# A change to a kernel

A Trainium2 kernel in Tile for eight cores. Each change is traced through the code before it is run; then its result is given, and at the end why.

## The inputs

From the reference program:

~~~python
kernel_name = 'mk_seq_preln_d1_jaxref_r8_90a8a0'
~~~

The reference program's inputs, by name, type and shape, before any split over the cores:

~~~text
L0_attn_hidden_states: bfloat16 [4, 512, 512]
L0_attn_Wq: bfloat16 [4096, 512]
L0_attn_Wk: bfloat16 [1024, 512]
L0_attn_Wv: bfloat16 [1024, 512]
L0_attn_Wo: bfloat16 [512, 4096]
L0_attn_Wg: bfloat16 [4096, 512]
L0_attn_Win: bfloat16 [32, 512]
L0_attn_dt_bias: bfloat16 [32]
L0_attn_A_log_bias: bfloat16 [32]
L0_attn_gnorm_w: bfloat16 [128]
L0_ffn_W: bfloat16 [512, 512]
L0_ffn_b: bfloat16 [512]
L0_ffn_Wq: bfloat16 [256, 512]
L0_ffn_Wk: bfloat16 [256, 512]
L0_ffn_A: bfloat16 [8, 16, 512]
L0_ffn_Bm: bfloat16 [8, 512, 16]
~~~

## The kernel

This version passes the check below.

~~~python
import numpy as np
import concourse.bass as bass
from concourse import mybir
from contextlib import ExitStack
F32 = mybir.dt.float32
BF = mybir.dt.bfloat16
FH = mybir.dt.float16
AF = mybir.ActivationFunctionType
OP = mybir.AluOpType
AX = mybir.AxisListType
GROUPS = [list(range(8))]
RANK = ("core_a", "core_b", "hbm")
NLE = "natural_log_exp_and_others"
def input_shard_spec():
    return {
        "L0_attn_hidden_states": (None, RANK, None),
        "L0_attn_Wq": (RANK, None),
        "L0_attn_Wk": (RANK, None),
        "L0_attn_Wv": (RANK, None),
        "L0_attn_Wg": (RANK, None),
        "L0_attn_Wo": (None, RANK),
        "L0_attn_Win": (RANK, None),
        "L0_attn_dt_bias": (RANK,),
        "L0_attn_A_log_bias": (RANK,),
        "L0_ffn_W": (RANK, None),
        "L0_ffn_Wq": (RANK, None),
        "L0_ffn_Wk": (RANK, None),
        "L0_ffn_A": (RANK, None, None),
        "L0_ffn_Bm": (RANK, None, None),
    }
def _bf16(a):
    import ml_dtypes
    return np.ascontiguousarray(a).astype(ml_dtypes.bfloat16)
def _tables():
    l = np.arange(512, dtype=np.float32)
    inv = (1.0 / 10000.0 ** (np.arange(0, 128, 2, dtype=np.float32) / 128)).astype(np.float32)
    ang = (inv[:, None] * l[None, :]).astype(np.float32)
    cos = np.concatenate([np.cos(ang), np.cos(ang)], 0)
    sin = np.concatenate([-np.sin(ang), np.sin(ang)], 0)
    rope = np.stack([cos, sin], 1).astype(np.float16)
    eye = np.eye(128, dtype=np.float32)
    one = np.ones((128, 128), np.float32)
    tri = np.triu(one)
    low = np.tril(one, -1)
    f32 = np.stack([eye, tri, low, one, -tri], 1)
    bft = _bf16(np.concatenate([eye, one / 128], 1))
    k = np.arange(64)
    j = np.arange(128)
    dl = np.ones((80, 256), np.float16)
    dl[:64, :128] = np.minimum(j, 64)[None, :] == k[:, None] + 1
    dl[:64, 128:] = j[None, :] - 64 == k[:, None]
    dr = np.zeros((80, 4, 128), np.float16)
    dr[:64, :, :64] = np.where(k[:, None] + 1 > k[None, :], -60000.0, 0.0)[:, None, :]
    dr[:64, :, 64:] = np.where(k[:, None] > k[None, :], -60000.0, 0.0)[:, None, :]
    for s in range(2):
        for h in range(4):
            dr[72 + s * 4 + h, h] = 1.0
    dtab = np.concatenate([dl, dr.reshape(80, 512)], 1)
    return rope, f32, bft, eye.astype(np.float16), dtab
def kernel(tc, ins, outs):
    nc = tc.nc
    ins = {k: v[tuple(slice(None) for _ in v.shape)] for k, v in ins.items()}
    E_ = mybir.EngineType
    with tc.manual_schedule(engines={E_.PE, E_.Activation, E_.DVE, E_.SP, E_.Pool}):
        _body(tc, nc, ins, outs[0])
def _body(tc, nc, ins, out):
    x = ins["L0_attn_hidden_states"]
    rope_np, f32_np, bft_np, eyeh_np, dt_np = _tables()
    rope_d = nc.inline_tensor(rope_np, name="ropetab")
    f_d = nc.inline_tensor(f32_np, name="f32tab")
    b_d = nc.inline_tensor(bft_np, name="bftab")
    h_d = nc.inline_tensor(eyeh_np, name="eyeh")
    d_d = nc.inline_tensor(dt_np, name="decaytab")
    def act(o, i, f, **kw):
        return nc.scalar.activation(out=o, in_=i, func=f, **kw)
    tt = nc.vector.tensor_tensor
    mm = nc.tensor.matmul
    NG = dict(skip_group_check=True)
    with ExitStack() as es:
        const = es.enter_context(tc.sbuf_pool(name="const", bufs=1))
        big = es.enter_context(tc.sbuf_pool(name="big", bufs=1))
        work = es.enter_context(tc.sbuf_pool(name="work", bufs=2))
        dram = es.enter_context(tc.tile_pool(name="dram", bufs=1, space=bass.MemoryType.DRAM))
        ps = es.enter_context(tc.psum_pool(name="ps", bufs=1))
        BANKS = {"A": 4, "py": 2, "pm": 2}
        def psum(tag, shape, dt=F32, name="pt"):
            return ps.tile(shape, dt, name=name, tag=tag, bufs=BANKS[tag])
        esA = ExitStack()
        pa = esA.enter_context(tc.sbuf_pool(name="phaseA", bufs=1))
        nc.scalar.preload_act_table_set(NLE)
        xo = [big.tile([128, 512], BF, name=f"xo{p}") for p in range(2)]
        for p in range(2):
            nc.sync.dma_start(out=xo[p][:], in_=x[2 * p : 2 * p + 2].rearrange("b q c -> (b q) c"))
        eyeh = const.tile([128, 128], FH, name="eyeh")
        nc.scalar.dma_start(out=eyeh[:], in_=h_d[:])
        ct = const.tile([128, 256], BF, name="ct")
        nc.sync.dma_start(out=ct[:], in_=b_d[:])
        ident = ct[:, 0:128]
        ones_m = ct[:, 128:256]
        wraw = big.tile([128, 16, 512], BF, name="wraw", tag="E")
        wq, wg, wkv = wraw[:, 0:4, :], wraw[:, 4:8, :], wraw[:, 12:14, :]
        win = pa.tile([4, 512], BF, name="win")
        nc.sync.dma_start(out=wkv[:, 0, :], in_=ins["L0_attn_Wk"])
        nc.sync.dma_start(out=wkv[:, 1, :], in_=ins["L0_attn_Wv"])
        nc.sync.dma_start(out=win[:], in_=ins["L0_attn_Win"])
        nc.sync.dma_start(out=wq, in_=ins["L0_attn_Wq"].rearrange("(t p) c -> p t c", p=128))
        cs = const.tile([128, 2, 512], FH, name="cs")
        nc.sync.dma_start(out=cs[:], in_=rope_d[:])
        sm = const.tile([128, 8], BF, name="sm")
        nc.gpsimd.dma_start(out=sm[:, 0:4], in_=ins["L0_attn_dt_bias"].unsqueeze(0).to_broadcast([128, 4]))
        nc.gpsimd.dma_start(out=sm[:, 4:8], in_=ins["L0_attn_A_log_bias"].unsqueeze(0).to_broadcast([128, 4]))
        gnb = const.tile([128, 1], BF, name="gnb")
        nc.gpsimd.dma_start(out=gnb[:], in_=ins["L0_attn_gnorm_w"].unsqueeze(1))
        ft = const.tile([128, 5, 128], F32, name="ft")
        LW = pa.tile([80, 16, 256], FH, name="LW")
        BD = pa.tile([80, 16, 512], FH, name="BD")
        fa = pa.tile([16, 512], BF, name="fa")
        fb = pa.tile([128, 4, 16], BF, name="fb")
        bias = const.tile([128, 512], BF, name="bias")
        def late_loads():
            q = nc.gpsimd
            wraw2 = pa.tile([128, 8, 512], BF, name="wraw2", tag="xv")
            wo, fl = wraw2[:, 0:4, :], wraw2[:, 4, :]
            q.dma_start(out=wo, in_=ins["L0_attn_Wo"].rearrange("(t p) c -> p t c", p=128))
            q.dma_start(out=fl[0:64], in_=ins["L0_ffn_W"])
            q.dma_start(out=fl[64:96], in_=ins["L0_ffn_Wq"])
            q.dma_start(out=fl[96:128], in_=ins["L0_ffn_Wk"])
            q.dma_start(out=fa[:], in_=ins["L0_ffn_A"].rearrange("e r c -> (e r) c"))
            q.dma_start(out=fb[:], in_=ins["L0_ffn_Bm"].rearrange("e (t p) r -> p (e t) r", p=128))
            q.dma_start(out=bias[:], in_=ins["L0_ffn_b"].unsqueeze(0).to_broadcast([128, 512]))
            return wo, fl
        eps = const.tile([128, 1], F32, name="eps")
        nc.vector.memset(eps[:], 1e-5)
        one1 = const.tile([128, 1], F32, name="one1")
        nc.vector.memset(one1[:], 1.0)
        def ln_stats(src):
            st = work.tile([128, 6], F32, name="st")
            mv = work.tile([128, 2], F32, name="mv")
            nc.vector.bn_stats(out=st[:], in_=src)
            nc.vector.bn_aggr(out=mv[:], in_=st[:])
            lv = work.tile([128, 1], F32, name="lv")
            act(lv[:], mv[:, 1:2], AF.Ln, bias=eps[:, 0:1])
            rs = work.tile([128, 1], F32, name="rs")
            act(rs[:], lv[:], AF.Exp, scale=-0.5)
            return mv, rs
        def ln_apply(src, dst, mv, rs):
            nc.vector.tensor_scalar(
                out=dst, in0=src, scalar1=mv[:, 0:1], scalar2=rs[:, 0:1], op0=OP.subtract, op1=OP.mult
            )
        xnT = [big.tile([128, 8, 512], FH, name=f"xnT{p}", tag=f"xnT{p}") for p in range(2)]
        lns = [ln_stats(xo[p][:]) for p in range(2)]
        snds = []
        for p in range(2):
            xn = work.tile([128, 512], FH, name="xn")
            ln_apply(xo[p][:], xn[:], *lns[p])
            pt = psum("A", [128, 4, 128], FH, name="pxt")
            for kt in range(4):
                nc.tensor.transpose(out=pt[:, kt, :], in_=xn[:, kt * 128 : kt * 128 + 128], identity=eyeh[:])
            snd = work.tile([128, 512], FH, name="snd")
            nc.vector.tensor_copy(out=snd[:], in_=pt[:].rearrange("p a b -> p (a b)"))
            snds.append(snd)
        def bcasts(items):
            with tc.collective(
                replica_groups=GROUPS, shared_outs=[d for d, _, _ in items], sems=len(items)
            ) as cc:
                incs = [
                    cc.remote_dma_broadcast_einops(d, s_, remote_sem=sem, repeat=pat)
                    for (d, s_, pat), sem in zip(items, cc.sems)
                ]
                for (d, _, _), sem, inc in zip(items, cc.sems, incs):
                    cc.wait_inc(sem, inc, acquire=[d])
        bcasts([(xnT[p][:], snds[p][:], "R p f -> S p R f") for p in range(2)])
        nc.gpsimd.dma_start(out=ft[:], in_=f_d[:])
        nc.gpsimd.dma_start(out=LW[:], in_=d_d[:, 0:256].unsqueeze(1).to_broadcast([80, 16, 256]))
        nc.gpsimd.dma_start(out=BD[:], in_=d_d[:, 256:768].unsqueeze(1).to_broadcast([80, 16, 512]))
        nc.gpsimd.dma_start(out=wg, in_=ins["L0_attn_Wg"].rearrange("(t p) c -> p t c", p=128))
        def xT(b, kt):
            o = kt * 128 + (b % 2) * 64
            return xnT[b // 2][:, :, o : o + 64]
        wqT = big.tile([128, 4, 512], BF, name="wqT")
        wgT = big.tile([128, 4, 512], BF, name="wgT")
        wkT = big.tile([128, 4, 128], BF, name="wkT")
        wvT = big.tile([128, 4, 132], BF, name="wvT")
        woT = big.tile([128, 4, 512], BF, name="woT")
        gnw = const.tile([128, 1], F32, name="gnw")
        def tr4(srcs, n=128, rows=128):
            p = psum("A", [n, 4, rows], BF, name="pw")
            for j, s in enumerate(srcs):
                nc.tensor.transpose(out=p[:, j, :], in_=s, identity=ct[0:rows, 0:rows])
            return p
        def kts(s):
            return [s[:, kt * 128 : kt * 128 + 128] for kt in range(4)]
        nc.vector.tensor_copy(out=wkT[:], in_=tr4(kts(wkv[:, 0, :]))[:])
        nc.vector.tensor_copy(out=wvT[:, :, 0:128], in_=tr4(kts(wkv[:, 1, :]))[:])
        nc.vector.tensor_copy(out=wvT[:, :, 128:132], in_=tr4(kts(win[:]), rows=4)[:])
        for kt in range(4):
            p = tr4([wq[:, t, kt * 128 : kt * 128 + 128] for t in range(4)])
            d = wqT[:, kt, :].rearrange("p (a b) -> p a b", a=4)
            if kt % 2:
                nc.vector.tensor_copy(out=d, in_=p[:])
            else:
                nc.scalar.copy(out=d, in_=p[:])
        nc.vector.tensor_copy(out=gnw[:], in_=gnb[:])
        def wg_tr(kt):
            p = tr4([wg[:, t, kt * 128 : kt * 128 + 128] for t in range(4)])
            nc.scalar.copy(out=wgT[:, kt, :].rearrange("p (a b) -> p a b", a=4), in_=p[:])
        def wo_tr(h):
            p = tr4([wo[:, t, h * 128 : h * 128 + 128] for t in range(4)])
            act(woT[:, h, :].rearrange("p (a b) -> p a b", a=4), p[:], AF.Copy, scale=gnw[:, 0:1])
        fs = pa.tile([128, 4, 144], BF, name="fs")
        fbs = pa.tile([16, 512], BF, name="fbs")
        fwT = big.tile([128, 8, 576], BF, name="fwT")
        bmT = big.tile([128, 512], BF, name="bmT")
        def ffn_tr():
            nc.scalar.copy(out=fs[:, :, 0:128], in_=tr4(kts(fl))[:])
            nc.scalar.copy(out=fs[:, :, 128:144], in_=tr4(kts(fa[:]), rows=16)[:])
            nc.scalar.copy(
                out=fbs[:], in_=tr4([fb[:, t, :] for t in range(4)], n=16)[:].rearrange("p a b -> p (a b)")
            )
        qT = big.tile([128, 4, 4, 512], FH, name="qT")
        kT = big.tile([128, 4, 512], FH, name="kT")
        vsb = big.tile([128, 16, 128], BF, name="vsb")
        ktok = big.tile([128, 16, 128], FH, name="ktok")
        dz = const.tile([128, 16, 4], F32, name="dz")
        def mm4(p, lts, b):
            for kt in range(4):
                mm(p, lhsT=lts(kt), rhs=xT(b, kt), start=kt == 0, stop=kt == 3)
        def swap(raw, n):
            swp = pa.tile([128, 4, 512], FH, name="swp", bufs=2)
            nc.sync.dma_start(out=swp[0:64, 0:n], in_=raw[64:128, 0:n])
            nc.sync.dma_start(out=swp[64:128, 0:n], in_=raw[0:64, 0:n])
            return swp
        def rope(dst, raw, swp, n):
            tt(out=dst, in0=raw[:, 0:n], in1=cs[:, 0:1, :].to_broadcast([128, n, 512]), op=OP.mult)
            yield
            tt(out=swp[:, 0:n], in0=swp[:, 0:n], in1=cs[:, 1:2, :].to_broadcast([128, n, 512]), op=OP.mult)
            tt(out=dst, in0=dst, in1=swp[:, 0:n], op=OP.add)
            yield
        def k_proj(pr, raw):
            for b in (2 * pr, 2 * pr + 1):
                p = psum("A", [128, 512], name="pk")
                mm4(p[:], lambda kt: wkT[:, kt, :], b)
                nc.scalar.copy(out=raw[:, b % 2, :], in_=p[:])
        def v_proj(b, xvf):
            for t2 in range(2):
                p = psum("A", [128, 2, 132], name="pv")
                for u in range(2):
                    t = 2 * t2 + u
                    for kt in range(4):
                        mm(
                            p[:, u, :], lhsT=xvf[:, 2 * kt + b % 2, 128 * t : 128 * t + 128], rhs=wvT[:, kt, :],
                            start=kt == 0, stop=kt == 3,
                        )
                c = 4 * b + 2 * t2
                nc.vector.tensor_copy(out=dz[:, c : c + 2, :], in_=p[:, :, 128:132])
                nc.scalar.copy(out=vsb[:, c : c + 2, :], in_=p[:, :, 0:128])
        def k_tok(b):
            p = psum("A", [128, 4, 128], FH, name="pkt")
            for t in range(4):
                nc.tensor.transpose(out=p[:, t, :], in_=kT[:, b, t * 128 : t * 128 + 128], identity=eyeh[:])
            nc.vector.tensor_copy(out=ktok[:, 4 * b : 4 * b + 4, :], in_=p[:])
        ea = const.tile([128, 4], F32, name="ea")
        act(ea[:], sm[:, 4:8], AF.Exp)
        kropes = []
        for pr in range(2):
            raw = pa.tile([128, 4, 512], FH, name="raw", bufs=2)
            xv = pa.tile([128, 8, 8, 64], FH, name="xv")
            xsrc = xnT[pr][:].rearrange("p r (k b q) -> p k b r q", b=2, q=64)
            xdst = xv[:].rearrange("p (k b) r q -> p k b r q", b=2)
            for b2 in range(2):
                nc.vector.tensor_copy(out=xdst[:, :, b2], in_=xsrc[:, :, b2])
            k_proj(pr, raw)
            swp = swap(raw, 2)
            r = rope(kT[:, 2 * pr : 2 * pr + 2, :], raw, swp, 2)
            xvf = xv[:].rearrange("p m r q -> p m (r q)")
            for b in (2 * pr, 2 * pr + 1):
                v_proj(b, xvf)
            next(r)
            kropes.append(r)
        raws = {}
        def q_proj(b, hs):
            if b not in raws:
                raws[b] = pa.tile([128, 4, 512], FH, name="raw", bufs=2)
            for h in hs:
                p = psum("A", [128, 512], name="pq")
                mm4(p[:], lambda kt: wqT[:, kt, h * 128 : h * 128 + 128], b)
                nc.scalar.copy(out=raws[b][:, h, :], in_=p[:])
        gsd = dram.tile([2, 16, 4, 3, 128], FH, name="gsd")
        egd = dram.tile([16, 4, 128], FH, name="egd")
        eG = big.tile([128, 16, 512], FH, name="eG")
        wdec = const.tile([128, 16, 4], F32, name="wdec")
        dec = const.tile([128, 16, 4], F32, name="dec")
        def c64(name):
            return pa.tile([128, 16, 4], F32, name=name)
        def decays():
            z = c64("z")
            tt(out=z[:], in0=dz[:], in1=sm[:, 0:4].unsqueeze(1).to_broadcast([128, 16, 4]), op=OP.add)
            az = c64("az")
            nc.vector.scalar_tensor_tensor(out=az[:], in0=z[:], scalar=-1.0, in1=z[:], op0=OP.mult, op1=OP.min)
            ez = c64("ez")
            act(ez[:], az[:], AF.Exp)
            lz = c64("lz")
            act(lz[:], ez[:], AF.Ln, bias=one1[:, 0:1])
            yield
            dt = c64("dt")
            nc.vector.scalar_tensor_tensor(out=dt[:], in0=z[:], scalar=0.0, in1=lz[:], op0=OP.max, op1=OP.add)
            dtc = c64("dtc")
            nc.vector.tensor_scalar_max(out=dtc[:], in0=dt[:], scalar1=1e-19)
            l3 = pa.tile([128, 2, 64], F32, name="l3")
            act(l3[:], dtc[:].rearrange("p a b -> p (a b)").unsqueeze(1).to_broadcast([128, 2, 64]), AF.Ln)
            g = c64("g")
            nc.vector.scalar_tensor_tensor(
                out=g[:], in0=dt[:], scalar=-1.0, in1=ea[:].unsqueeze(1).to_broadcast([128, 16, 4]),
                op0=OP.mult, op1=OP.mult,
            )
            g3 = pa.tile([128, 2, 64], F32, name="g3")
            nc.vector.tensor_scalar_max(
                out=g3[:], in0=g[:].rearrange("p a b -> p (a b)").unsqueeze(1).to_broadcast([128, 2, 64]), scalar1=-200.0
            )
            yield
            g3f = g3[:].rearrange("p a b -> p (a b)")
            l3f = l3[:].rearrange("p a b -> p (a b)")
            pg = psum("pm", [128, 4, 128], name="pgt")
            pt = pg[:, 3, :].rearrange("p (w a b) -> p w a b", w=2, b=4)
            mm(pg[:, 0, :], lhsT=g3f, rhs=ft[:, 1, :], start=True, stop=True, **NG)
            mm(pg[:, 1, :], lhsT=g3f, rhs=ft[:, 4, :], start=False, stop=False, **NG)
            mm(pg[:, 1, :], lhsT=l3f, rhs=ft[:, 0, :], start=False, stop=True, **NG)
            mm(pg[:, 3, 0:64], lhsT=ft[:, 2, :], rhs=g3[:, 0, :], start=False, stop=True, **NG)
            mm(pg[:, 3, 64:128], lhsT=ft[:, 3, :], rhs=g3[:, 0, :], start=False, stop=True, **NG)
            gs = pa.tile([128, 3, 128], FH, name="gs")
            nc.vector.tensor_copy(out=gs[:, 0:2], in_=pg[:, 0:2, :])
            tt(out=gs[64:128, 0:2], in0=pg[64:128, 0:2, :], in1=gs[64:128, 0:2], op=OP.subtract)
            wd = c64("wd")
            tt(out=wd[:], in0=l3[:, 0, :].rearrange("p (a b) -> p a b", b=4), in1=pt[:, 0], op=OP.add)
            nc.vector.tensor_copy(out=gs[:, 2], in_=gs[:, 1])
            eg = pa.tile([64, 128], FH, name="eg")
            act(eg[:], pg[0:64, 0, :], AF.Exp)
            act(dec[:], pt[:, 1], AF.Exp)
            act(wdec[:], wd[:], AF.Exp)
            nc.sync.dma_start(
                out=gsd[:].rearrange("s c h w i -> (s c h) (w i)"), in_=gs[:].rearrange("p w i -> p (w i)")
            )
            nc.sync.dma_start(out=egd[:].rearrange("c h i -> (c h) i"), in_=eg[:])
            yield
        def decay_loads():
            for s in range(2):
                r = 72 + s * 4
                nc.sync.dma_start(
                    out=LW[r : r + 4], in_=gsd[s, :, :, 1:3, :].rearrange("c h w i -> h c (w i)")
                )
            for h in range(4):
                nc.sync.dma_start(
                    out=BD[64 + 2 * h : 66 + 2 * h, :, h * 128 : h * 128 + 128], in_=gsd[:, :, h, 0, :]
                )
        def load_eG(pr):
            nc.sync.dma_start(
                out=eG[:, 8 * pr : 8 * pr + 8, :].rearrange("p c f -> p (c f)"),
                in_=egd[8 * pr : 8 * pr + 8].rearrange("c h i -> (c h i)").unsqueeze(0).to_broadcast([128, 4096]),
            )
        S = big.tile([128, 4, 3, 512], BF, name="S")
        xss = {}
        def xs_scale(b):
            for n in range(3):
                c = 4 * b + n
                xs = pa.tile([128, 4, 128], BF, name="xs", bufs=4)
                for h in range(4):
                    eng = nc.vector if h < 2 else nc.gpsimd
                    eng.tensor_scalar_mul(out=xs[:, h, :], in0=vsb[:, c, :], scalar1=wdec[:, c, h : h + 1])
                xss[c] = xs
        def states(b, n):
            c = 4 * b + n
            pc = psum("pm", [128, 4, 128], name="pc")
            mm(pc[:], lhsT=ktok[:, c, :], rhs=xss.pop(c)[:], start=True, stop=True)
            if n == 0:
                nc.scalar.copy(out=S[:, b, 0, :], in_=pc[:].rearrange("p a b -> p (a b)"))
            else:
                for h in range(4):
                    hs = slice(h * 128, h * 128 + 128)
                    nc.vector.scalar_tensor_tensor(
                        out=S[:, b, n, hs], in0=S[:, b, n - 1, hs], scalar=dec[:, c, h : h + 1],
                        in1=pc[:, h, :], op0=OP.mult, op1=OP.add,
                    )
        wo, fl = late_loads()
        chain = decays()
        next(chain)
        q_proj(0, range(0, 2))
        next(chain)
        next(kropes[0])
        next(kropes[1])
        q_proj(0, range(2, 4))
        next(chain)
        swp0 = swap(raws[0], 4)
        k_tok(0)
        k_tok(1)
        q_proj(1, range(0, 2))
        xs_scale(0)
        decay_loads()
        r0 = rope(qT[:, 0], raws[0], swp0, 4)
        next(r0)
        k_tok(2)
        k_tok(3)
        q_proj(1, range(2, 4))
        swp1 = swap(raws[1], 4)
        load_eG(0)
        next(r0)
        E = big.tile([128, 16, 4, 128], BF, name="E", tag="E")
        def decay(c):
            pd = psum("A", [128, 4, 128], name="pd")
            for a in range(2):
                sl = slice(64 * a, 64 * a + 64)
                mm(
                    pd[:, :, sl], lhsT=LW[:, c, 128 * a : 128 * a + 128],
                    rhs=BD[:, c, :].rearrange("p (h i) -> p h i", h=4)[:, :, sl], start=True, stop=True, **NG,
                )
            act(E[:, c], pd[:], AF.Exp)
        for n in range(4):
            q_proj(2, [n])
            if n < 2:
                wg_tr(2 * n)
                wg_tr(2 * n + 1)
            if n < 3:
                states(0, n)
            if n >= 2:
                for m in range(3):
                    decay(3 * (n - 2) + m)
        swp2 = swap(raws[2], 4)
        load_eG(1)
        r1 = rope(qT[:, 1], raws[1], swp1, 4)
        next(r1)
        next(r1)
        xs_scale(1)
        for n in range(4):
            q_proj(3, [n])
            for m in range(3):
                if 6 + 3 * n + m < 16:
                    decay(6 + 3 * n + m)
            if n >= 1:
                states(1, n - 1)
        swp3 = swap(raws[3], 4)
        r2 = rope(qT[:, 2], raws[2], swp2, 4)
        next(r2)
        next(r2)
        xs_scale(2)
        r3 = rope(qT[:, 3], raws[3], swp3, 4)
        gate = big.tile([128, 4, 4, 512], BF, name="gate")
        def scores(c):
            b, tk = c // 4, slice(c % 4 * 128, c % 4 * 128 + 128)
            psc = psum("pm", [128, 4, 128], name="psc")
            mm(psc[:], lhsT=kT[:, b, tk], rhs=qT[:, b, :, tk], start=True, stop=True)
            tt(out=E[:, c], in0=psc[:], in1=E[:, c], op=OP.mult)
            if c % 4:
                e = eG[:, c, :].rearrange("p (h i) -> p h i", h=4)
                nc.gpsimd.tensor_tensor(out=e, in0=qT[:, b, :, tk], in1=e, op=OP.mult)
        def gate_unit(u):
            b, h = u // 4, u % 4
            p = psum("A", [128, 512], name="pg")
            mm4(p[:], lambda kt: wgT[:, kt, h * 128 : h * 128 + 128], b)
            act(gate[:, b, h, :], p[:], AF.Silu)
            scores(u)
        def chunk_a(c):
            b, n = c // 4, c % 4
            py = psum("py", [128, 4, 128], name="py")
            mm(py[:], lhsT=vsb[:, c, :], rhs=E[:, c], start=True, stop=True, **NG)
            if n > 0:
                for h in range(4):
                    hs = slice(h * 128, h * 128 + 128)
                    mm(py[:, h, :], lhsT=S[:, b, n - 1, hs], rhs=eG[:, c, hs], start=False, stop=True, **NG)
            act(E[:, c], py[:], AF.Square)
            g = gate[:, b, :, n * 128 : n * 128 + 128]
            tt(out=g, in0=py[:], in1=g, op=OP.mult)
        rss, y2s, parts = {}, {}, {}
        def rstd(b):
            nc.scalar.preload_act_table_set(NLE)
            ms = psum("pm", [128, 16], name="ms")
            for n in range(4):
                for h in range(4):
                    m = 4 * n + h
                    mm(ms[:, m : m + 1], lhsT=E[:, 4 * b + n, h, :], rhs=ones_m[:, 0:1], start=True, stop=True, **NG)
            lr = work.tile([128, 16], F32, name="lr")
            act(lr[:], ms[:], AF.Ln, bias=eps[:, 0:1])
            rss[b] = work.tile([128, 16], BF, name="rss")
            act(rss[b][:], lr[:], AF.Exp, scale=-0.5)
        def chunk_c(c):
            b, n = c // 4, c % 4
            if n == 0:
                y2s[b] = pb.tile([128, 4, 4, 128], BF, name="y2")
            pr_ = psum("pm", [128, 4, 128], name="prr")
            for h in range(4):
                m = 4 * n + h
                mm(
                    pr_[:, h, :], lhsT=rss[b][:, m : m + 1].to_broadcast([128, 128]), rhs=ident,
                    start=True, stop=True, **NG,
                )
            g = gate[:, b, :, n * 128 : n * 128 + 128]
            y2 = y2s[b]
            for a in range(2):
                w16 = slice(16 * (2 * n + a), 16 * (2 * n + a) + 16)
                tt(
                    out=y2[:, :, :, w16],
                    in0=g[:, :, 64 * a : 64 * a + 64].rearrange("p h (t u) -> p h t u", u=16),
                    in1=pr_[:, :, 64 * a : 64 * a + 64].rearrange("p h (t u) -> p h t u", u=16),
                    op=OP.mult,
                )
        def wo_piece(b, t):
            if t == 0:
                parts[b] = pb.tile([128, 4, 512], BF, name="part")
            po = psum("A", [128, 512], name="po")
            for h in range(4):
                mm(po[:], lhsT=y2s[b][:, h, t, :], rhs=woT[:, h, :], start=h == 0, stop=h == 3)
            nc.scalar.copy(out=parts[b][:, t, :], in_=po[:])
        alls = [big.tile([128, 8, 512], BF, name=f"alls{p}", tag=f"xnT{p}") for p in range(2)]
        red = [big.tile([128, 512], BF, name=f"red{p}") for p in range(2)]
        def reduce_batch(b, part):
            dst = red[b // 2][64 * (b % 2) : 64 * (b % 2) + 64, :]
            with tc.collective(replica_groups=GROUPS, shared_outs=[dst], shared_ins=[part[:]], sems=1) as cc:
                (s,) = cc.sems
                inc = cc.remote_dma_broadcast_einops(
                    dst, part[:], remote_sem=s, reduce="R (S p) t c -> S (t p) c", op=OP.add
                )
                cc.wait_inc(s, inc, acquire=[dst], acquire_for_writing=[part[:]])
        yos = {}
        def ffn(pr):
            x2 = pb.tile([128, 512], F32, name="x2", bufs=1)
            tt(out=x2[:], in0=xo[pr][:], in1=red[pr][:], op=OP.add)
            mv, rs = ln_stats(x2[:])
            yield
            xn = pb.tile([128, 512], FH, name="xnf", bufs=1)
            ln_apply(x2[:], xn[:], mv, rs)
            pt_ = psum("A", [128, 4, 128], FH, name="pft")
            for kt in range(4):
                nc.tensor.transpose(out=pt_[:, kt, :], in_=xn[:, kt * 128 : kt * 128 + 128], identity=eyeh[:])
            xT_ = pb.tile([128, 4, 128], FH, name="xTf", bufs=1)
            nc.vector.tensor_copy(out=xT_[:], in_=pt_[:])
            tt(out=x2[:], in0=x2[:], in1=bias[:], op=OP.add)
            yield
            pqk = psum("A", [128, 8, 64], name="pqk")
            ph = psum("A", [128, 8, 16], name="ph")
            pw_ = psum("A", [128, 512], name="pwf")
            for kt in range(4):
                o = kt * 144
                mm(pqk[:], lhsT=xT_[:, kt, :], rhs=fwT[:, :, o + 64 : o + 128], start=kt == 0, stop=kt == 3)
            for kt in range(4):
                o = kt * 144
                mm(ph[:], lhsT=xT_[:, kt, :], rhs=fwT[:, :, o + 128 : o + 144], start=kt == 0, stop=kt == 3)
            for kt in range(4):
                o = kt * 144
                mm(pw_[:], lhsT=xT_[:, kt, :], rhs=fwT[:, :, o : o + 64], start=kt == 0, stop=False)
            ksb = pb.tile([128, 8, 32], F32, name="ksb", bufs=1)
            act(ksb[:], pqk[:, :, 32:64], AF.Copy)
            pr_ = pb.tile([128, 8, 32], F32, name="prod", bufs=1)
            tt(out=pr_[:], in0=pqk[:, :, 0:32], in1=ksb[:], op=OP.mult)
            sc = work.tile([128, 8], F32, name="scf")
            nc.vector.tensor_reduce(out=sc[:], in_=pr_[:], axis=AX.X, op=OP.add)
            mx = work.tile([128, 1], F32, name="mx")
            nc.vector.tensor_reduce(out=mx[:], in_=sc[:], axis=AX.X, op=OP.max)
            sc2 = work.tile([128, 8], F32, name="sc2")
            nc.vector.tensor_scalar(out=sc2[:], in0=sc[:], scalar1=mx[:, 0:1], scalar2=None, op0=OP.subtract)
            ex = work.tile([128, 8], F32, name="ex")
            sm_ = work.tile([128, 1], F32, name="smx")
            act(ex[:], sc2[:], AF.Exp, scale=float(1.0 / np.sqrt(32.0)), accum_out=sm_[:])
            yield
            rv = work.tile([128, 1], F32, name="rv")
            nc.vector.reciprocal(out=rv[:], in_=sm_[:])
            hw = pb.tile([128, 8, 16], BF, name="hw", bufs=1)
            nc.vector.scalar_tensor_tensor(
                out=hw[:], in0=ph[:], scalar=rv[:, 0:1], in1=ex[:].unsqueeze(2).to_broadcast([128, 8, 16]),
                op0=OP.mult, op1=OP.mult,
            )
            pht = psum("A", [128, 128], BF, name="pht")
            nc.tensor.transpose(out=pht[:], in_=hw[:].rearrange("p a b -> p (a b)"), identity=ident)
            hT = pb.tile([128, 128], BF, name="hT", bufs=1)
            nc.vector.tensor_copy(out=hT[:], in_=pht[:])
            yield
            mm(pw_[:], lhsT=hT[:], rhs=bmT[:], start=False, stop=True)
            yo = pb.tile([128, 512], BF, name="yo", bufs=1)
            tt(out=yo[:], in0=pw_[:], in1=x2[:], op=OP.add)
            yos[pr] = yo
            yield
        def gather(pr):
            bcasts([(alls[pr][:], yos[pr][:], "R q c -> S q R c")])
            for b2 in range(2):
                nc.sync.dma_start(
                    out=out[2 * pr + b2].rearrange("(r q) c -> q r c", q=64),
                    in_=alls[pr][64 * b2 : 64 * b2 + 64, :, :],
                )
        f0 = ffn(0)
        for u in range(28):
            if u < 16:
                gate_unit(u)
            if 4 <= u < 20:
                chunk_a(u - 4)
            if u < 2:
                next(r3)
            if u == 1:
                ffn_tr()
            if u == 2:
                xs_scale(3)
            if u < 3:
                states(2, u)
            elif 4 <= u < 7:
                states(3, u - 4)
            if 3 <= u < 7:
                wo_tr(u - 3)
            if u == 7:
                bcasts(
                    [
                        (fwT[:], fs[:].rearrange("p a b -> p (a b)"), "R p f -> S p R f"),
                        (bmT[:], fbs[:], "R p f -> S (R p) f"),
                    ]
                )
                esA.close()
                pb = es.enter_context(tc.sbuf_pool(name="phaseB", bufs=2, reuse_waits="tile"))
            if u in (7, 11, 15, 19):
                rstd(u // 4 - 1)
                if u < 15:
                    nc.scalar.preload_act_table_set("silu_and_others")
            if 8 <= u < 24:
                chunk_c(u - 8)
            if 12 <= u:
                wo_piece((u - 12) // 4, u % 4)
                if u % 4 == 3:
                    reduce_batch((u - 12) // 4, parts[(u - 12) // 4])
        for _ in f0:
            pass
        gather(0)
        for _ in ffn(1):
            pass
        gather(1)
~~~

## The check

Each version is built for the chip and then run in the instruction-level simulator with its race detector on. The run must end, and the outputs must be finite and agree with the reference within bounds. A version can fail by a data race, a semaphore race, a deadlock, NaN or inf, wrong values, a read of memory that it has not written, or a refusal by the build. The simulator fills memory that was never written with NaN and refuses most reads of bytes that still belong to an earlier tile. Tile gives a tile its slot at its first write; tiles of one tag take their slots in the order in which the code first writes them, while other ready work may be reordered; a deadlock over slots is found when the kernel is built.

## Change 1, to the kernel above

~~~diff
--- before.py
+++ after.py
@@ -147,18 +147,19 @@
             nc.vector.tensor_scalar(
                 out=dst, in0=src, scalar1=mv[:, 0:1], scalar2=rs[:, 0:1], op0=OP.subtract, op1=OP.mult
             )
-        xnT = [big.tile([128, 8, 512], FH, name=f"xnT{p}", tag=f"xnT{p}") for p in range(2)]
+        xb = [big.tile([128, 8, 256], FH, name=f"xb{b}") for b in range(4)]
         lns = [ln_stats(xo[p][:]) for p in range(2)]
         snds = []
-        for p in range(2):
+        def send_prep(p):
             xn = work.tile([128, 512], FH, name="xn")
             ln_apply(xo[p][:], xn[:], *lns[p])
             pt = psum("A", [128, 4, 128], FH, name="pxt")
             for kt in range(4):
                 nc.tensor.transpose(out=pt[:, kt, :], in_=xn[:, kt * 128 : kt * 128 + 128], identity=eyeh[:])
-            snd = work.tile([128, 512], FH, name="snd")
-            nc.vector.tensor_copy(out=snd[:], in_=pt[:].rearrange("p a b -> p (a b)"))
-            snds.append(snd)
+            for b2 in range(2):
+                snd = work.tile([128, 4, 64], FH, name="snd", bufs=4)
+                nc.vector.tensor_copy(out=snd[:], in_=pt[:, :, 64 * b2 : 64 * b2 + 64])
+                snds.append(snd)
         def bcasts(items):
             with tc.collective(
                 replica_groups=GROUPS, shared_outs=[d for d, _, _ in items], sems=len(items)
@@ -169,14 +170,15 @@
                 ]
                 for (d, _, _), sem, inc in zip(items, cc.sems, incs):
                     cc.wait_inc(sem, inc, acquire=[d])
-        bcasts([(xnT[p][:], snds[p][:], "R p f -> S p R f") for p in range(2)])
+        send_prep(0)
+        send_prep(1)
+        bcasts([(xb[b][:], snds[b][:].rearrange("p k q -> p (k q)"), "R p f -> S p R f") for b in range(4)])
         nc.gpsimd.dma_start(out=ft[:], in_=f_d[:])
         nc.gpsimd.dma_start(out=LW[:], in_=d_d[:, 0:256].unsqueeze(1).to_broadcast([80, 16, 256]))
         nc.gpsimd.dma_start(out=BD[:], in_=d_d[:, 256:768].unsqueeze(1).to_broadcast([80, 16, 512]))
         nc.gpsimd.dma_start(out=wg, in_=ins["L0_attn_Wg"].rearrange("(t p) c -> p t c", p=128))
         def xT(b, kt):
-            o = kt * 128 + (b % 2) * 64
-            return xnT[b // 2][:, :, o : o + 64]
+            return xb[b][:, :, kt * 64 : kt * 64 + 64]
         wqT = big.tile([128, 4, 512], BF, name="wqT")
         wgT = big.tile([128, 4, 512], BF, name="wgT")
         wkT = big.tile([128, 4, 128], BF, name="wkT")
@@ -193,7 +195,7 @@
         nc.vector.tensor_copy(out=wkT[:], in_=tr4(kts(wkv[:, 0, :]))[:])
         nc.vector.tensor_copy(out=wvT[:, :, 0:128], in_=tr4(kts(wkv[:, 1, :]))[:])
         nc.vector.tensor_copy(out=wvT[:, :, 128:132], in_=tr4(kts(win[:]), rows=4)[:])
-        for kt in range(4):
+        def wq_tr(kt):
             p = tr4([wq[:, t, kt * 128 : kt * 128 + 128] for t in range(4)])
             d = wqT[:, kt, :].rearrange("p (a b) -> p a b", a=4)
             if kt % 2:
@@ -236,11 +238,10 @@
             tt(out=swp[:, 0:n], in0=swp[:, 0:n], in1=cs[:, 1:2, :].to_broadcast([128, n, 512]), op=OP.mult)
             tt(out=dst, in0=dst, in1=swp[:, 0:n], op=OP.add)
             yield
-        def k_proj(pr, raw):
-            for b in (2 * pr, 2 * pr + 1):
-                p = psum("A", [128, 512], name="pk")
-                mm4(p[:], lambda kt: wkT[:, kt, :], b)
-                nc.scalar.copy(out=raw[:, b % 2, :], in_=p[:])
+        def k_proj(b, raw):
+            p = psum("A", [128, 512], name="pk")
+            mm4(p[:], lambda kt: wkT[:, kt, :], b)
+            nc.scalar.copy(out=raw[:, b % 2, :], in_=p[:])
         def v_proj(b, xvf):
             for t2 in range(2):
                 p = psum("A", [128, 2, 132], name="pv")
@@ -248,7 +249,7 @@
                     t = 2 * t2 + u
                     for kt in range(4):
                         mm(
-                            p[:, u, :], lhsT=xvf[:, 2 * kt + b % 2, 128 * t : 128 * t + 128], rhs=wvT[:, kt, :],
+                            p[:, u, :], lhsT=xvf[:, kt, 128 * t : 128 * t + 128], rhs=wvT[:, kt, :],
                             start=kt == 0, stop=kt == 3,
                         )
                 c = 4 * b + 2 * t2
@@ -264,17 +265,17 @@
         kropes = []
         for pr in range(2):
             raw = pa.tile([128, 4, 512], FH, name="raw", bufs=2)
-            xv = pa.tile([128, 8, 8, 64], FH, name="xv")
-            xsrc = xnT[pr][:].rearrange("p r (k b q) -> p k b r q", b=2, q=64)
-            xdst = xv[:].rearrange("p (k b) r q -> p k b r q", b=2)
-            for b2 in range(2):
-                nc.vector.tensor_copy(out=xdst[:, :, b2], in_=xsrc[:, :, b2])
-            k_proj(pr, raw)
+            xvw = pa.tile([128, 2, 4, 512], FH, name="xv")
+            for b in (2 * pr, 2 * pr + 1):
+                nc.vector.tensor_copy(
+                    out=xvw[:, b % 2].rearrange("p k (r q) -> p k r q", q=64),
+                    in_=xb[b][:].rearrange("p r (k q) -> p k r q", q=64),
+                )
+                k_proj(b, raw)
+                v_proj(b, xvw[:, b % 2])
+                wq_tr(b)
             swp = swap(raw, 2)
             r = rope(kT[:, 2 * pr : 2 * pr + 2, :], raw, swp, 2)
-            xvf = xv[:].rearrange("p m r q -> p m (r q)")
-            for b in (2 * pr, 2 * pr + 1):
-                v_proj(b, xvf)
             next(r)
             kropes.append(r)
         raws = {}
@@ -287,7 +288,7 @@
                 nc.scalar.copy(out=raws[b][:, h, :], in_=p[:])
         gsd = dram.tile([2, 16, 4, 3, 128], FH, name="gsd")
         egd = dram.tile([16, 4, 128], FH, name="egd")
-        eG = big.tile([128, 16, 512], FH, name="eG")
+        eG = big.tile([128, 16, 512], FH, name="eG", tag="eG")
         wdec = const.tile([128, 16, 4], F32, name="wdec")
         dec = const.tile([128, 16, 4], F32, name="dec")
         def c64(name):
@@ -429,17 +430,18 @@
         next(r1)
         next(r1)
         xs_scale(1)
+        r2 = rope(qT[:, 2], raws[2], swp2, 4)
+        next(r2)
         for n in range(4):
             q_proj(3, [n])
             for m in range(3):
                 if 6 + 3 * n + m < 16:
                     decay(6 + 3 * n + m)
+            if n == 1:
+                next(r2)
             if n >= 1:
                 states(1, n - 1)
         swp3 = swap(raws[3], 4)
-        r2 = rope(qT[:, 2], raws[2], swp2, 4)
-        next(r2)
-        next(r2)
         xs_scale(2)
         r3 = rope(qT[:, 3], raws[3], swp3, 4)
         gate = big.tile([128, 4, 4, 512], BF, name="gate")
@@ -502,16 +504,20 @@
                     op=OP.mult,
                 )
         def wo_piece(b, t):
-            if t == 0:
-                parts[b] = pb.tile([128, 4, 512], BF, name="part")
+            nt = 2 if b == 3 else 4
+            if t % nt == 0:
+                parts[b] = pb.tile([128, nt, 512], BF, name="part", tag=f"part{nt}")
             po = psum("A", [128, 512], name="po")
             for h in range(4):
                 mm(po[:], lhsT=y2s[b][:, h, t, :], rhs=woT[:, h, :], start=h == 0, stop=h == 3)
-            nc.scalar.copy(out=parts[b][:, t, :], in_=po[:])
-        alls = [big.tile([128, 8, 512], BF, name=f"alls{p}", tag=f"xnT{p}") for p in range(2)]
+            nc.scalar.copy(out=parts[b][:, t % nt, :], in_=po[:])
+            if t % nt == nt - 1:
+                reduce_rows(b, parts[b], t + 1 - nt)
+        alls = []
         red = [big.tile([128, 512], BF, name=f"red{p}") for p in range(2)]
-        def reduce_batch(b, part):
-            dst = red[b // 2][64 * (b % 2) : 64 * (b % 2) + 64, :]
+        def reduce_rows(b, part, t0):
+            r0 = 64 * (b % 2) + 16 * t0
+            dst = red[b // 2][r0 : r0 + 16 * part.shape[1], :]
             with tc.collective(replica_groups=GROUPS, shared_outs=[dst], shared_ins=[part[:]], sems=1) as cc:
                 (s,) = cc.sems
                 inc = cc.remote_dma_broadcast_einops(
@@ -577,28 +583,35 @@
             yos[pr] = yo
             yield
         def gather(pr):
-            bcasts([(alls[pr][:], yos[pr][:], "R q c -> S q R c")])
+            al, yo = alls[0][:, pr], yos[pr]
+            if pr == 0:
+                bcasts([(al, yo[:], "R q c -> S q R c")])
+            else:
+                bcasts([(al[64 * a : 64 * a + 64], yo[64 * a : 64 * a + 64], "R q c -> S q R c") for a in range(2)])
             for b2 in range(2):
                 nc.sync.dma_start(
-                    out=out[2 * pr + b2].rearrange("(r q) c -> q r c", q=64),
-                    in_=alls[pr][64 * b2 : 64 * b2 + 64, :, :],
+                    out=out[2 * pr + b2].rearrange("(r q) c -> q r c", q=64), in_=al[64 * b2 : 64 * b2 + 64],
                 )
         f0 = ffn(0)
-        for u in range(28):
+        for u in range(29):
             if u < 16:
                 gate_unit(u)
+            if u in (8, 12, 16):
+                rstd(u // 4 - 2)
+                if u < 16:
+                    nc.scalar.preload_act_table_set("silu_and_others")
             if 4 <= u < 20:
                 chunk_a(u - 4)
-            if u < 2:
+            if u == 0 or u == 2:
                 next(r3)
             if u == 1:
                 ffn_tr()
-            if u == 2:
+            if 2 <= u < 5:
+                states(2, u - 2)
+            elif 6 <= u < 9:
+                states(3, u - 6)
+            if u == 5:
                 xs_scale(3)
-            if u < 3:
-                states(2, u)
-            elif 4 <= u < 7:
-                states(3, u - 4)
             if 3 <= u < 7:
                 wo_tr(u - 3)
             if u == 7:
@@ -608,21 +621,27 @@
                         (bmT[:], fbs[:], "R p f -> S (R p) f"),
                     ]
                 )
+            if u == 8:
                 esA.close()
                 pb = es.enter_context(tc.sbuf_pool(name="phaseB", bufs=2, reuse_waits="tile"))
-            if u in (7, 11, 15, 19):
-                rstd(u // 4 - 1)
-                if u < 15:
-                    nc.scalar.preload_act_table_set("silu_and_others")
-            if 8 <= u < 24:
-                chunk_c(u - 8)
-            if 12 <= u:
-                wo_piece((u - 12) // 4, u % 4)
-                if u % 4 == 3:
-                    reduce_batch((u - 12) // 4, parts[(u - 12) // 4])
-        for _ in f0:
-            pass
+            if 9 <= u < 21:
+                chunk_c(u - 9)
+            elif u in (21, 22):
+                chunk_c(2 * u - 30)
+                chunk_c(2 * u - 29)
+            if 13 <= u:
+                wo_piece((u - 13) // 4, (u - 13) % 4)
+            if u == 20:
+                rstd(3)
+                alls.append(big.tile([128, 2, 8, 512], BF, name="alls", tag="eG"))
+            if u == 27:
+                next(f0)
+        f1 = ffn(1)
+        for _ in range(3):
+            next(f0)
+        next(f1)
+        next(f0)
         gather(0)
-        for _ in ffn(1):
-            pass
+        for _ in range(4):
+            next(f1)
         gather(1)
~~~

### Trace

1. The diff, in order.
 - `xnT` (two tiles, 8 KiB per partition) becomes `xb[0..3]`, each `[128, 8, 256]` FH, 4 KiB. `snd` becomes four tiles `[128, 4, 64]`, `bufs=4`.
 - The first broadcast has 4 items and 4 semaphores instead of 2. `xT` indexes `xb[b]`.
 - The `wqT` loop becomes `wq_tr(kt)`, called inside the K/V loop. `k_proj` takes one batch, `v_proj` indexes `xvf[:, kt, ...]`, and `xvw` is `[128, 2, 4, 512]` under the name `xv`.
 - `eG` gets tag `eG`, and `r2` moves before and into the `q_proj(3)` loop.
 - `wo_piece` uses `part4`/`part2` tiles and `reduce_rows`. `alls` is one `[128, 2, 8, 512]` tile with tag `eG`.
 - `gather(1)` sends two halves. The main loop is 29 trips with moved `rstd`, `states`, `xs_scale(3)`, `chunk_c`, `wo_piece` and pool close.
 - The tail interleaves `f0` and `f1`.

2. Broadcast layout. `xo[p]` holds rows `(b q)`, so columns 64*b2.. of `pt` belong to batch 2p+b2, and `snds` is appended in order 0,1,2,3. A `snd` row is (k q) = 256 elements, landing in `xb[b][:, R, :]`. `xT(b, kt)` reads `kt*64 : kt*64+64` over 8 ranks, giving 512 columns. That is one bank of fp32, with the same values as before. Each `snd` has its own slot (4 x 512 B).

3. V path. The copy maps `p r (k q)` to `p k r q`, so `xvw[:, b%2]` is `[128, 4, 512]` with token r*64+q. `xvf[:, kt, 128*t : 128*t+128]` is channel block kt, as `wvT[:, kt, :]` needs. Is the single `xv` slot safe at pr=1? Its first write waits for the `v_proj` matmuls of batches 0 and 1, which stand earlier on PE. `wraw2` takes the slot after batch 3. Closed.

4. `wq_tr(b)` runs for b = 0,1,2,3 and fills all four `wqT[:, kt]` before `q_proj(0, ...)`. `wq` lies in `wraw` (tag `E`), and `E` is first written in `decay(0)`, later than both `wq_tr` and `wg_tr`. Closed.

5. `r2`. `swp2` takes the slot of `swp0`, whose rope `r0` ended earlier. `raws[3]`, first written in `q_proj(3, [0])`, takes the slot of `raws[1]`, last read by the first `next(r1)`. `swp3` takes the slot of `swp1`, finished by the second `next(r1)`. The second `next(r2)` at n=1 stands before `scores(8)` by a wide margin. No cycle.

6. `states` and `xs_scale(3)`. There are 12 `xs` tiles over 4 slots. The batch-3 tiles, numbers 9, 10, 11, need 5, 6, 7 freed; 7 is batch 2, n=1, used at u=3. `xs_scale(3)` is at u=5. `states(3, n)` runs at u=6,7,8, and the u=8 call precedes `esA.close()` in the same trip. `chunk_a(13)` at u=17 reads `S[:, 3, 0]`. `fs` and `fbs` are read at u=7, `wo_tr` ends at u=6, and `r3` ends at u=2. Nothing in `pa` is used after u=8.

7. `rstd`. u=8 gives b=0, after `chunk_a(0..3)` at u=4..7; u=12 gives 1, u=16 gives 2, and u=20 gives 3 after `chunk_a(15)` at u=19. `rss` has 2 slots: `rss[2]` at u=16 replaces `rss[0]`, last read by `chunk_c(3)` at u=12. `rss[3]` at u=20 replaces `rss[1]`, last read at u=16. Table sets: NLE then Silu are restored at u=8 and 12. At u=16 no gate unit follows.

8. `chunk_c` and `wo_piece`. c = u-9 through u=20 (c=11); u=21 gives 12, 13 and u=22 gives 14, 15. `wo_piece(b, t)` is at u = 13+4b+t. For b=0 the first is u=13, after `chunk_c(3)` at u=12; for b=3 it is u=25..28. `y2s[2]` is first written at u=17, and `y2s[0]` is last read at u=16. `y2s[3]` comes at u=21, after `y2s[1]` at u=20. Closed.

9. `reduce_rows`. For b=3, t=1: t0=0, r0=64, 32 rows. For t=3: t0=2, r0=96, 32 rows. `(t p)` is 2*16 = 32. For the other batches r0 is 0 or 64 with 64 rows. `part2` is two slots of 2 KiB, added to the later pool only, which replaces a much larger `phaseA`. All rows of `red` are written before use.

10. `alls` under tag `eG`: 2*8*512*2 = 16384 B, equal to 16*512*2 of `eG`. The last reads of `eG` are the `chunk_a(15)` matmuls at u=19, and the first write of `alls` is in `gather(0)`. `al[64*a : 64*a+64]` is `[64, 8, 512]` against `yo[64*a...]` `[64, 512]`. Closed.

11. The tail. The stages of `ffn` are: (1) allocate and write `x2`, statistics; (2) normalise, transpose, add bias to `x2`; (3) matmuls and softmax; (4) `hw`, `hT`; (5) `yo = pw_ + x2`. By hand: at u=27, `next(f0)` is f0 stage 1. Then `for _ in range(3): next(f0)` runs f0 stages 2, 3, 4. Then `next(f1)` is f1 stage 1. Then `next(f0)` is f0 stage 5.
 Question: does f1 stage 1 have a slot for its `x2`? The declaration, untouched by the diff (hunk offsets are +6 on both sides of it), is `x2 = pb.tile([128, 512], F32, name="x2", bufs=1)`. There is one slot, and f0's `x2` holds it.

12. When is that slot freed? The last reader of f0's `x2` is `tt(out=yo[:], in0=pw_[:], in1=x2[:], op=OP.add)` in stage 5. The write that needs the slot is `tt(out=x2[:], in0=xo[pr][:], in1=red[pr][:], op=OP.add)` of f1 stage 1. `tt` is `nc.vector.tensor_tensor`, so both are on VectorE, and the f1 write is earlier in the code. The Trainium skill describes the VectorE queue as strict FIFO. In that order the f1 write waits for a release that only the instruction behind it can bring. In the earlier code f0 was drained with `for _ in f0` before f1 began, so this did not occur.

13. Could reordering save it? Ready work may be moved ahead in general, and f0 stage 5 would be ready. But the body runs under `tc.manual_schedule(engines={E_.PE, E_.Activation, E_.DVE, E_.SP, E_.Pool})`, which names DVE. By that name the written order is the engine's order, so the later add cannot pass. The printed code does not show that call's internals, so a small doubt stays.

14. The other `bufs=1` tiles. `xnf`, `xTf`, `ksb`, `prod`, `hw`, `hT` and `yo` of f1 are first written in its stages 2 to 5, after f0's last use. `gather(0)` reads `yo` of f0 before f1 writes its own. `x2` alone crosses.

15. Weighing. Layouts, row ranges, pool close and table loads close. The one fault is the single slot of `x2` under the interleaving, certain wherever the DVE order is the written order, and it would be met when the build allocates slots. The forecast is a deadlock over the `x2` slot.

Verdict before the run: it deadlocks (chance of passing: 20 in 100).

### Result

The version deadlocked.

~~~text
concourse.bass_interp.DeadlockException: Deadlock detected!
Tile x2_1516 (needed by I-1517, InstTensorTensor from kernel.py::530) is waiting for a slot of tag 'x2' (without tag= or offset=, a tile's tag is its name) of pool 'phaseB' (bufs=1); all of that tag's slots are held by x2_1450.
If the tiles on a line above must be live at the same time, raise bufs= for their tag or give some of them another tag.
Core 0, ins I-1520, InstBNStats from kernel.py::139 deadlocked waiting for instruction I-1517, InstTensorTensor from kernel.py::530 to complete in instruction I-1520
Core 0, ins I-1521, InstBNStatsAggregate from kernel.py::140 deadlocked waiting for instruction I-1520, InstBNStats from kernel.py::139 to complete in instruction I-1521
Core 0, ins I-1523, InstActivation from kernel.py::75 deadlocked waiting for instruction I-1521, InstBNStatsAggregate from kernel.py::140 to complete in instruction I-1523
Core 0, ins I-1525, InstActivation from kernel.py::75 deadlocked waiting for instruction I-1523, InstActivation from kernel.py::75 to complete in instruction I-1525
Core 0, ins I-1528, InstTensorTensor from kernel.py::582 deadlocked waiting for instruction I-1521, InstBNStatsAggregate from kernel.py::140 to start in instruction I-1528
Core 0, ins I-1531, InstRemoteDMABroadcastHostgenTriggerAnt from kernel.py::168 deadlocked waiting for instruction I-1528, InstTensorTensor from kernel.py::582 to complete in instruction I-1531
Core 0, ins I-1532, InstRemoteWaitInc from kernel.py::172 deadlocked waiting for instruction I-1531, InstRemoteDMABroadcastHostgenTriggerAnt from kernel.py::168 to complete in instruction I-1532
Core 0, ins I-1533, InstDMACopy from kernel.py::592 deadlocked waiting for instruction I-1532, InstRemoteWaitInc from kernel.py::172 to complete in instruction I-1533
Core 0, ins I-1534, InstDMACopy from kernel.py::592 deadlocked waiting for instruction I-1532, InstRemoteWaitInc from kernel.py::172 to complete in instruction I-1534
[cut]
~~~

## Trying a fix

Steps 11 and 12 found this fault: `x2_1450` is the `x2` of `f0`, and `x2_1516`, needed by I-1517, is that of `f1`. The message, cut at its end, names only tag `x2` of `phaseB`. Two live tiles need two slots, which keeps the interleaving.

~~~diff
--- before.py
+++ after.py
@@ -527,5 +527,5 @@
         yos = {}
         def ffn(pr):
-            x2 = pb.tile([128, 512], F32, name="x2", bufs=1)
+            x2 = pb.tile([128, 512], F32, name="x2", bufs=2)
             tt(out=x2[:], in0=xo[pr][:], in1=red[pr][:], op=OP.add)
             mv, rs = ln_stats(x2[:])
~~~

The first add of `f1` takes the second slot, so the last stage of `f0` can follow it on VectorE. Only two `x2` tiles exist. The slot adds 2 KiB per partition to `phaseB`, which stays well below the closed `phaseA`. That add still waits for the batch-3 reductions, which need nothing from `gather(0)`. The remaining risk is a race in the split collectives or the `eG` reuse that the deadlock hid. Chance of passing: 89 in 100.

The patched version passed the check.

The run confirms that a second `x2` slot removes the deadlock, that `phaseB` still fits, and that no race showed behind it in the split collectives or the `eG` reuse. It does not show the patched version on a chip, where it was not run. The patch cures the fault for the check and adds no order: the interleaved tail and every other part of the change stay, for 2 KiB more per partition.

## Why change 1 failed

The deciding rule comes from the message and from the `manual_schedule` list, which includes DVE: VectorE work keeps its written order, so a later read cannot free a slot for an earlier write. Before the change, `for _ in f0: pass` ended f0 before f1 began, and one slot of `x2` was enough.

On a chip. The build stops while the instructions are being ordered, so no program exists and nothing reaches a chip.

The trace in hindsight. The forecast was right, and for the right cause. Steps 11 and 12 decided it: they count the five stages of `ffn`, place f1's first write of `x2` before f0's stage 5, and name the single slot.

Step 13 rested on what `manual_schedule` does, which the printed code does not show. The result settles that doubt: I-1528 waits for I-1521 "to start", so the `yo` add could not pass f1's statistics. Step 14's finding that "`x2` alone crosses" holds as well: in the patched version the other `bufs=1` tiles keep their one slot, and it passes.

To carry over. When two generators that used to be drained in turn are interleaved under a manual schedule, go through each tag that both of them use. Where the second generator's first write of a tile needs a slot that the first still holds, check whether the last use that frees it stands behind that write on the same engine, or depends on work that does. `bufs=1` is the case here; a tag with more slots fails in the same way once all of them are held.
